# A change to a kernel

A Trainium2 kernel in raw Bass. Each change is traced through the code before it is run; then its result is given, and at the end why.

## The inputs

From the reference program:

~~~python
kernel_name = 'mk_seq_postln_d1_jaxref_r4_52b46f'
~~~

The reference program's inputs, by name, type and shape:

~~~text
L0_attn_x: float32 [4, 2048, 256]
L0_attn_Wq: float32 [256, 256]
L0_attn_bq: float32 [256]
L0_attn_Wk: float32 [256, 64]
L0_attn_bk: float32 [64]
L0_attn_Wv: float32 [256, 64]
L0_attn_bv: float32 [64]
L0_attn_Wo: float32 [256, 256]
L0_attn_bo: float32 [256]
L0_ffn_gate_w: float32 [32, 256]
L0_ffn_e_bias: float32 [32]
L0_ffn_up_w: float32 [32, 128, 256]
L0_ffn_down_w: float32 [32, 256, 128]
L0_ffn_shared_up_w: float32 [512, 256]
L0_ffn_shared_down_w: float32 [256, 512]
~~~

## The kernel

This version passes the check below. Parts that the changes do not touch are left out, as marked.

~~~python
import numpy as np
import concourse.bass as bass
from concourse import mybir
from concourse.alu_op_type import AluOpType as ALU
from contextlib import ExitStack
B, T, D = 4, 2048, 256
NH, NG, DH = 16, 4, 16
HPG = NH // NG
NE, FI, NSH = 32, 128, 512
NX = NE + NSH // FI
NGR, EPG, TOPG, TOPK = 8, 4, 4, 6
EPS = 1e-5
P = 128
C = D // P
NT = T // P
CH = 512
TPC = CH // P
NC = T // CH
QKV = D + 2 * NG * DH
QK = D + NG * DH
ROW = 64
M_ROW = 3 * DH
# ... lines 23 to 28 stand in the diff
    ACT = mybir.ActivationFunctionType
    AX = mybir.AxisListType
    ctx = ExitStack()
    with ctx:
        def sb(name, shape, dt, where=ctx):
            return where.enter_context(nc.sbuf_tensor(name, shape, dt))
        def pb(name, shape, dt, where):
            return where.enter_context(nc.psum_tensor(name, shape, dt))
        def sems(where, *names):
            return [where.enter_context(nc.semaphore(n)) for n in names]
        up_w = sb("up_w", [P, NX, C, 2, FI], f16)
        dn_w = sb("dn_w", [P, NX, 2 * D], f16)
        qkv_w = sb("qkv_w", [P, C, 2, QKV], f16)
        wo_w = sb("wo_w", [P, C, 2 * D], f16)
        gate_w = sb("gate_w", [P, C, 2, NE], f16)
        cos_t = sb("cos_t", [P, NT, DH], f32)
        sin_t = sb("sin_t", [P, NT, DH], f32)
        b_qkv = sb("b_qkv", [P, QKV], f32)
        b_o = sb("b_o", [P, D], f32)
        b_e = sb("b_e", [P, NE], f32)
        id32 = sb("id32", [P, P], f32)
        id16 = sb("id16", [P, P], f16)
        idb = sb("idb", [P, P], bf16)
        fut = sb("fut", [P, P], bf16)
        attn = sb("attn", [P, NT * D], f32)
        xhl = attn[:, :].bitcast(f16).rearrange("p (s c t) -> p s c t", s=2, c=C)
        def retire(names):
            numbers = [s.num for s in names]
            assert numbers == list(range(numbers[0], numbers[0] + len(numbers)))
            nc.all_engine_barrier(sems_to_clear=range(numbers[0], numbers[0] + len(numbers)))
        st = ExitStack()
        with st:
            w_stage = sb("w_stage", [P, 2 * NX * C * FI], f32, st)
            s_stage = sb("s_stage", [P, C * (QKV + D + NE)], f32, st)
            n_up = NX * C * FI
            qo, oo, go = 0, C * QKV, C * (QKV + D)
            s_const, s_wup, s_wdn, s_small, s_whi, s_wlo = S = sems(
# ... lines 66 to 80 left out
            def _(sp):
                sp.dma_start(s_stage[:, qo:oo], wqkv).then_inc(s_small, 16)
                sp.dma_start(s_stage[:, oo:go], wo).then_inc(s_small, 16)
                sp.dma_start(s_stage[:, go:go + C * NE], gate).then_inc(s_small, 16)
                sp.dma_start(w_stage[:, 0:n_up], up).then_inc(s_wup, 16)
                sp.dma_start(w_stage[:, n_up:2 * n_up], down).then_inc(s_wdn, 16)
                for dst, src in consts:
                    sp.dma_start(dst, src).then_inc(s_const, 16)
                sp.wait_ge(s_const, 16 * len(consts))
            @block.scalar
            def _(act):
                for s, src, scale, hi, _lo in splits:
                    act.wait_ge(s, 48 if s is s_small else 16)
                    nc.scalar.activation(hi, src, ACT.Copy, scale=scale).then_inc(s_whi, 1)
            @block.vector
            def _(dve):
                for n, (s, src, scale, hi, lo) in enumerate(splits):
                    dve.wait_ge(s_whi, n + 1)
                    nc.vector.scalar_tensor_tensor(out=lo, in0=src, scalar=scale, in1=hi,
                                                   op0=ALU.mult, op1=ALU.subtract).then_inc(s_wlo, 1)
                dve.wait_ge(s_wlo, len(splits))
            del block
            nblk = S
        retire(nblk)
        with nc.Fori(0, B) as b:
            qkv_ctx = ExitStack()
# ... lines 107 to 116 stand in the diff
                x1t = sb("x1t", [P, 2, C, T], f16, ffn_ctx)
                ct = sb("ct", [P, T], f16, ffn_ctx)
                sel_w = sb("sel_w", [P, NX, P], f16, ffn_ctx)
                route(nc, sb, pb, sems, retire, b, x, select, sel_w, attn, wo_w, b_o, gate_w, b_e, id32, id16, x1, x1t, ct)
                with nc.Fori(0, NC) as n:
                    experts(nc, sb, pb, sems, retire, b, n, up_w, dn_w, sel_w, x1, x1t, ct, out)
def w_v(ap, width):
    return ap.rearrange("p (c n) -> p c n", n=width)
def project(nc, sb, pb, sems, retire, b, xt, xhl, qkv_w, b_qkv, cos_t, sin_t, id16, qs, ks, vs):
    f32, f16 = mybir.dt.float32, mybir.dt.float16
    ACT = mybir.ActivationFunctionType
    ph = ExitStack()
    with ph:
        xs = [sb(f"xs{n}", [P, C, CH], f32, ph) for n in range(2)]
        qkv = [sb(f"qkv{n}", [P, QKV], f32, ph) for n in range(2)]
        rc = [sb(f"rc{n}", [P, QK], f32, ph) for n in range(2)]
        rs = [sb(f"rs{n}", [P, QK], f32, ph) for n in range(2)]
        rot = [sb(f"rot{n}", [P, QK], f32, ph) for n in range(2)]
        qt = [sb(f"qt{n}", [P, NH * ROW], f16, ph) for n in range(2)]
        kt = [sb(f"kt{n}", [P, NG * 2 * P], f16, ph) for n in range(2)]
# ... lines 137 to 149 stand in the diff
            return qt[n][:, :].rearrange("p (h r) -> p h r", r=ROW)
        def k_rows(n, par, at):
            return kt[n][:, :].rearrange("p (g c) -> p g c", g=NG)[:, :, par * (P + ROW) + at:par * (P + ROW) + at + DH]
        ph2 = ExitStack()
        with ph2:
            block = ph2.enter_context(nc.Block())
            @block.sync
            def _(sp):
                for c in range(NC):
                    if c >= 2:
                        sp.wait_ge(s_xlo, c - 1)
                    sp.dma_start(xs[c % 2][:, :, :], xt[bass.ds(b, 1), :, :, c * CH:(c + 1) * CH].rearrange("o p c t -> p (o c) t")
                                 ).then_inc(s_x[c % 2], 16)
            @block.tensor
            def _(pe):
                for s in range(NT + 2):
                    if s < NT:
                        i = s
                        pe.wait_ge(s_xlo, i // TPC + 1)
                        if i >= 2:
                            pe.wait_ge(s_qkv, i - 1)
                        n = 0
                        for c in range(C):
                            for xp, wp in ((0, 0), (0, 1), (1, 0)):
                                mm = nc.tensor.matmul(pj[i % 2][:, 0:QKV], xhl[:, xp, c, i * P:(i + 1) * P], qkv_w[:, c, wp, :],
                                                      start=(n == 0), stop=(n == 3 * C - 1))
                                n += 1
                        mm.then_inc(s_proj, 1)
                    if s >= 2:
                        i = s - 2
                        pe.wait_ge(s_lo, 2 * i + 2 * 1)
                        if i >= 2:
                            pe.wait_ge(s_tqe, i - 1)
                            pe.wait_ge(s_tke, i - 1)
                        for j in range(8):
                            nc.tensor.transpose(tq[i % 2][:, j * P:(j + 1) * P], qt[i % 2][:, j * P:(j + 1) * P], id16[:, :])
                        for j in range(8):
                            mm = nc.tensor.transpose(tk[i % 2][:, j * P:(j + 1) * P], kt[i % 2][:, j * P:(j + 1) * P], id16[:, :])
                        mm.then_inc(s_tr, 1)
            @block.gpsimd
            def _(pool):
                for n in range(2):
                    nc.gpsimd.memset(qt[n][:, :].bitcast(f32), 0.0)
                    nc.gpsimd.memset(kt[n][:, :].bitcast(f32), 0.0).then_inc(s_set, 1)
                pool.wait_ge(s_set, 2)
                for n in range(2):
                    for par in range(2):
# ... lines 197 to 203 stand in the diff
                        pool.wait_ge(s_rot, i - 1)
                    for o in range(2):
                        src = qkv[i % 2][:, 0:QK].rearrange("p (h d e) -> p h d e", e=2, d=DH // 2)[:, :, :, 1 - o]
                        dst = rs[i % 2][:, :].rearrange("p (h d e) -> p h d e", e=2, d=DH // 2)[:, :, :, o]
                        sn = sin_t[:, i:i + 1, :].rearrange("p o (d e) -> p o d e", e=2)[:, :, :, o].to_broadcast([P, NH + NG, DH // 2])
                        nc.gpsimd.tensor_tensor(dst, src, sn, ALU.mult).then_inc(s_rs, 1)
            @block.scalar
            def _(act):
                def split(c):
                    act.wait_ge(s_x[c % 2], 16 * (c // 2 + 1))
                    nc.scalar.activation(xhl[:, 0, :, c * CH:(c + 1) * CH], xs[c % 2][:, :, :], ACT.Copy).then_inc(s_xhi, 1)
                split(0)
                act.wait_ge(s_set, 6)
                for s in range(1, NT + 4):
                    if s % TPC == 2 and s // TPC + 1 < NC:
                        split(s // TPC + 1)
# ... lines 220 to 226 stand in the diff
                        qh = heads(rot[i % 2][:, 0:D])
                        kh = heads(rot[i % 2][:, D:QK])
                        nc.scalar.activation(q_rows(i % 2)[:, :, 0:DH], qh, ACT.Copy).then_inc(s_hi, 1)
                        nc.scalar.activation(q_rows(i % 2)[:, :, DH:2 * DH], qh, ACT.Copy).then_inc(s_hi, 1)
                        for par in range(2):
                            nc.scalar.activation(k_rows(i % 2, par, 0), kh, ACT.Copy).then_inc(s_hi, 1)
                            nc.scalar.activation(k_rows(i % 2, par, 2 * DH), kh, ACT.Copy).then_inc(s_hi, 1)
                    if s >= 4:
                        i = s - 4
                        act.wait_ge(s_tr, i + 1)
                        nc.scalar.activation(ksv[:, :, i * P:(i + 1) * P], tk[i % 2][:, :].rearrange("p (j t) -> p j t", t=P),
                                             ACT.Copy).then_inc(s_tke, 1)
            @block.vector
            def _(dve):
                def split(c):
                    dve.wait_ge(s_xhi, c + 1)
                    nc.vector.tensor_tensor(xhl[:, 1, :, c * CH:(c + 1) * CH], xs[c % 2][:, :, :],
                                            xhl[:, 0, :, c * CH:(c + 1) * CH], ALU.subtract).then_inc(s_xlo, 1)
                split(0)
                for s in range(NT + 4):
                    if s % TPC == 2 and s // TPC + 1 < NC:
                        split(s // TPC + 1)
                    if s < NT:
                        i = s
                        dve.wait_ge(s_proj, i + 1)
                        if i >= 2:
                            dve.wait_ge(s_v, i - 1)
                            dve.wait_ge(s_rs, 2 * (i - 1))
                        nc.vector.tensor_tensor(qkv[i % 2][:, :], pj[i % 2][:, 0:QKV], b_qkv[:, :], ALU.add).then_inc(s_qkv, 1)
                        dve.wait_ge(s_qkv, i + 1)
                        if i >= 2:
                            dve.wait_ge(s_rot, i - 1)
                        cs = cos_t[:, i:i + 1, :].to_broadcast([P, NH + NG, DH])
                        nc.vector.tensor_tensor(heads(rc[i % 2][:, :]), heads(qkv[i % 2][:, 0:QK]), cs, ALU.mult).then_inc(s_rc, 1)
                    if 1 <= s <= NT:
                        i = s - 1
                        dve.wait_ge(s_rs, 2 * (i + 1))
                        dve.wait_ge(s_rc, i + 1)
                        if i >= 2:
                            dve.wait_ge(s_hi, 6 * (i - 1))
                            dve.wait_ge(s_lo, 2 * (i - 1))
                        nc.vector.tensor_tensor(rot[i % 2][:, :], rc[i % 2][:, :], rs[i % 2][:, :], ALU.add).then_inc(s_rot, 1)
                    if 2 <= s < NT + 2:
                        i = s - 2
                        dve.wait_ge(s_hi, 6 * (i + 1))
                        nc.vector.tensor_tensor(q_rows(i % 2)[:, :, 2 * DH:3 * DH], heads(rot[i % 2][:, 0:D]),
                                                q_rows(i % 2)[:, :, 0:DH], ALU.subtract).then_inc(s_lo, 1)
                        kr = kt[i % 2][:, :].rearrange("p (g c) -> p g c", g=NG)
                        klo = bass.AP(kr.tensor, kr.offset + DH, [kr.ap[0], [2 * P, NG], [P + ROW, 2], [1, DH]])
                        khi = bass.AP(kr.tensor, kr.offset, [kr.ap[0], [2 * P, NG], [P + ROW, 2], [1, DH]])
                        kh = rot[i % 2][:, D:QK].rearrange("p (g o d) -> p g o d", g=NG, o=1).to_broadcast([P, NG, 2, DH])
                        nc.vector.tensor_tensor(klo, kh, khi, ALU.subtract).then_inc(s_lo, 1)
                    if s >= 4 - 1:
                        i = s - 3
                        if i < NT:
                            dve.wait_ge(s_tr, i + 1)
# ... lines 283 to 519 stand in the diff
    dve.wait_ge(s_st, n + 1)
    nc.vector.bn_aggr(mv, st).then_inc(s_mv, 1)
    dve.wait_ge(s_sd, n + 1)
    nc.vector.reciprocal(rstd, sd).then_inc(s_rs, 1)
    dve.wait_ge(s_rs, n + 1)
def route(nc, sb, pb, sems, retire, b, x, select, sel_w, attn, wo_w, b_o, gate_w, b_e, id32, id16, x1, x1t, ct):
    f32, f16 = mybir.dt.float32, mybir.dt.float16
    ACT = mybir.ActivationFunctionType
    AX = mybir.AxisListType
    ph = ExitStack()
    with ph:
        xin = sb("xin", [P, NT, D], f32, ph)
        ah = [sb(f"ah{n}", [P, D], f16, ph) for n in range(2)]
        al = [sb(f"al{n}", [P, D], f16, ph) for n in range(2)]
        y0 = [sb(f"y0{n}", [P, D], f32, ph) for n in range(2)]
# ... lines 535 to 560 left out
        (s_x, s_xb, s_at, s_ah, s_al, s_w, s_y0, s_y1, s_st, s_mv, s_sd, s_eps, s_rs, s_n, s_xt, s_xh, s_xl, s_lg, s_sig, s_r, s_c0, s_ct, s_cte, s_sel) = S = sems(
# ... lines 562 to 565 left out
        with ph2:
            block = ph2.enter_context(nc.Block())
            @block.sync
            def _(sp):
                sp.dma_start(xin[:, :, :], x[bass.ds(b, 1), :, :].rearrange("o (i p) c -> p (o i) c", p=P)).then_inc(s_x, 16)
                sp.dma_start(sel_w[:, :, :], select).then_inc(s_sel, 16)
                sp.wait_ge(s_sel, 16)
            @block.gpsimd
            def _(pool):
# ... lines 575 to 582 left out
            def _(pe):
                for s in range(NT + 4):
                    if s < NT:
# ... lines 586 to 588 left out
                        for c in range(C):
                            mm = nc.tensor.transpose(ap_[i % 2][:, c * P:(c + 1) * P], attn[:, i * D + c * P:i * D + (c + 1) * P], id32[:, :])
                        mm.then_inc(s_at, 1)
                    if 1 <= s <= NT:
# ... lines 593 to 598 left out
                        for c in range(C):
                            mm = nc.tensor.matmul(wp_[i % 2][:, 0:D], al[i % 2][:, c * P:(c + 1) * P], wo_w[:, c, 0:D],
                                                  start=False, stop=(c == C - 1))
                        mm.then_inc(s_w, 1)
                    if 3 <= s < NT + 3:
# ... lines 604 to 607 left out
                        for c in range(C):
                            mm = nc.tensor.transpose(xp_[i % 2][:, c * P:(c + 1) * P], x1[:, i * D + c * P:i * D + (c + 1) * P], id32[:, :])
                        mm.then_inc(s_xt, 1)
                    if s >= 4:
# ... lines 612 to 614 left out
                        for c in range(C):
                            for xh, wh in ((0, 0), (0, 1), (1, 0)):
                                mm = nc.tensor.matmul(lg[:, i * NE:(i + 1) * NE], x1t[:, xh, c, i * P:(i + 1) * P], gate_w[:, c, wh, :],
                                                      start=(n == 0), stop=(n == 3 * C - 1))
                                n += 1
                        mm.then_inc(s_lg, 1)
                for half in range(2):
# ... lines 622 to 624 left out
                    for n in range(8):
                        mm = nc.tensor.transpose(cp[:, n * P:(n + 1) * P], cst[:, half * 8 + n, :], id16[:, :])
                    mm.then_inc(s_lg, 1)
            @block.scalar
            def _(act):
                for s in range(NT + 4):
                    if s < NT:
# ... lines 632 to 635 left out
                        nc.scalar.activation(ah[i % 2][:, :], ap_[i % 2][:, 0:D], ACT.Copy).then_inc(s_ah, 1)
                    if 2 <= s < NT + 2:
# ... lines 638 to 641 left out
                        if i >= 2:
                            act.wait_ge(s_rs, i - 1)
                        nc.scalar.activation(sd[i % 2][:, :], mv[i % 2][:, 1:2], ACT.Sqrt, bias=eps[:, :]).then_inc(s_sd, 1)
                    if 3 <= s < NT + 3:
                        i = s - 3
                        act.wait_ge(s_xt, i + 1)
                        nc.scalar.activation(x1t[:, 0, :, i * P:(i + 1) * P], xp_[i % 2][:, 0:D].rearrange("p (c t) -> p c t", c=C),
                                             ACT.Copy).then_inc(s_xh, 1)
# ... lines 650 to 652 left out
                for half in range(2):
                    act.wait_ge(s_lg, NT + half + 1)
                    nc.scalar.activation(ct[:, half * 1024:(half + 1) * 1024], cp[:, :], ACT.Copy).then_inc(s_cte, 1)
            @block.vector
            def _(dve):
# ... lines 658 to 682 left out
                done = [0]
# ... lines 684 to 732 left out
def experts(nc, sb, pb, sems, retire, b, n, up_w, dn_w, sel_w, x1, x1t, ct, out):
    f32, f16 = mybir.dt.float32, mybir.dt.float16
    ACT = mybir.ActivationFunctionType
    NB = 3
    ph = ExitStack()
    with ph:
# ... lines 739 to 755 left out
        (s_z, s_r, s_r2, s_cb, s_h, s_hi, s_lo, s_dn, s_t0, s_t1, s_t2, s_st, s_mv, s_sd, s_eps, s_rs, s_n, s_out) = S = sems(
            ph, "e_z", "e_r", "e_r2", "e_cb", "e_h", "e_hi", "e_lo", "e_dn", "e_t0", "e_t1", "e_t2", "e_st", "e_mv", "e_sd", "e_epsd", "e_rs",
            "e_n", "e_out")
# ... lines 759 to 763 left out
        with ph2:
            block = ph2.enter_context(nc.Block())
            @block.tensor
            def _(pe):
                for s in range(NX + 2):
                    if s < NX:
# ... lines 770 to 773 left out
                        for c in range(C):
                            for xh, wh in ((0, 0), (1, 0), (0, 1)):
                                mm = nc.tensor.matmul(z[e % 2][:, :], up_w[:, e, c, wh, :], x1t[:, xh, c, cols],
                                                      start=(k == 0), stop=(k == 3 * C - 1))
                                k += 1
                        mm.then_inc(s_z, 1)
# ... lines 780 to 782 left out
                    if s >= 2:
                        e = s - 2
                        pe.wait_ge(s_lo, e + 1)
                        for k in range(TPC):
                            nc.tensor.matmul(o[k][:, :], hh[e % NB][:, k * P:(k + 1) * P], dn_w[:, e, :], start=(e == 0), stop=False)
                            mm = nc.tensor.matmul(o[k][:, 0:D], hl[e % NB][:, k * P:(k + 1) * P], dn_w[:, e, 0:D],
                                                  start=False, stop=(e == NX - 1))
                        mm.then_inc(s_dn, 1)
            @block.scalar
            def _(act):
                for s in range(NX + 1):
# ... lines 794 to 799 left out
                    if s >= 1:
# ... lines 801 to 804 left out
                        nc.scalar.activation(hh[e % NB][:, :], h[e % NB][:, :], ACT.Copy).then_inc(s_hi, 1)
                act.wait_ge(s_dn, NX)
                for k in range(TPC):
                    nc.scalar.activation(t0[k][:, :], o[k][:, D:2 * D], ACT.Copy, scale=un).then_inc(s_t0, 1)
                act.wait_ge(s_eps, 1)
                for k in range(TPC):
                    act.wait_ge(s_mv, k + 1)
                    if k >= 2:
                        act.wait_ge(s_rs, k - 1)
                    nc.scalar.activation(sd[k % 2][:, :], mv[k % 2][:, 1:2], ACT.Sqrt, bias=eps[:, :]).then_inc(s_sd, 1)
            @block.gpsimd
            def _(pool):
                nc.gpsimd.memset(eps[:, :], EPS).then_inc(s_eps, 1)
                for e in range(NX):
# ... lines 819 to 821 left out
                    nc.gpsimd.tensor_tensor(r2[e % NB][:, :], r[e % NB][:, :], r[e % NB][:, :], ALU.mult).then_inc(s_r2, 1)
            @block.vector
            def _(dve):
                for s in range(NX + 1):
                    if s < NX:
# ... lines 827 to 829 left out
                        if e >= NB:
                            dve.wait_ge(s_lo, e - NB + 1)
                        nc.vector.tensor_tensor(h[e % NB][:, :], r2[e % NB][:, :], cb[e % 2][:, :], ALU.mult).then_inc(s_h, 1)
                    if s >= 1:
                        e = s - 1
                        dve.wait_ge(s_hi, e + 1)
                        if e >= NB:
                            dve.wait_ge(s_dn, e - NB + 1)
                        nc.vector.tensor_tensor(hl[e % NB][:, :], h[e % NB][:, :], hh[e % NB][:, :], ALU.subtract).then_inc(s_lo, 1)
                for k in range(TPC):
# ... lines 840 to 842 left out
                    nc.vector.scalar_tensor_tensor(out=t1[k % 2][:, :], in0=o[k][:, 0:D], scalar=un, in1=t0[k][:, :],
                                                   op0=ALU.mult, op1=ALU.add).then_inc(s_t1, 1)
# ... lines 845 to 847 left out
                    nc.vector.tensor_tensor(t2[k % 2][:, :], t1[k % 2][:, :], x1[:, bass.ds(n * (TPC * D) + k * D, D)], ALU.add).then_inc(s_t2, 1)
                    dve.wait_ge(s_t2, k + 1)
                    norm_steps(nc, dve, t2[k % 2][:, :], st[k % 2][:, :], mv[k % 2][:, :], sd[k % 2][:, :], rstd[k % 2][:, :], s_st, s_mv, s_sd, s_rs, k)
                    nc.vector.tensor_scalar(yo[:, k, :], t2[k % 2][:, :], mv[k % 2][:, 0:1], rstd[k % 2][:, :],
                                            ALU.subtract, ALU.mult).then_inc(s_n, 1)
            @block.sync
            def _(sp):
                for k in range(TPC):
                    sp.wait_ge(s_n, k + 1)
                    sp.dma_start(outv[:, bass.ds(b * NT + n * TPC + k, 1), :], yo[:, k:k + 1, :]).then_inc(s_out, 16)
                sp.wait_ge(s_out, 16 * TPC)
        retire(S)
def kernel(**inputs):
# ... lines 861 to 864 left out
    def rows(w):
        return w.reshape(C, P, -1).transpose(1, 0, 2)
# ... lines 867 to 870 left out
    arrays = {
        "x": a["attn_x"],
        "xt": a["attn_x"].reshape(B, T, C, P).transpose(0, 3, 2, 1),
        "wqkv": rows(np.concatenate([a["attn_Wq"], a["attn_Wk"], a["attn_Wv"]], axis=1)),
        "bqkv": every(np.concatenate([a["attn_bq"], a["attn_bk"], a["attn_bv"]])),
        "wo": rows(a["attn_Wo"]),
        "bo": every(a["attn_bo"]),
        "gate": rows(a["ffn_gate_w"].T),
# ... lines 879 to 882 left out
    pos = np.arange(T, dtype=np.float32)[:, None]
    freq = np.exp(-(np.arange(0, DH, 2, dtype=np.float32) / DH) * np.log(np.float32(10000.0)))
    angle = pos * freq
    cos = np.repeat(np.cos(angle), 2, axis=1)
    sin = np.stack([-np.sin(angle), np.sin(angle)], axis=-1).reshape(T, DH)
    tiles = lambda t: t.reshape(NT, P, DH).transpose(1, 0, 2).astype(np.float32)
    select = np.zeros((P, NX, P), np.float16)
    for e in range(NX):
        select[e, e] = select[NX + e, e] = 1.0
    arrays |= {
        "rope_cos": tiles(cos), "rope_sin": tiles(sin),
        "eye32": np.eye(P, dtype=np.float32), "eye16": np.eye(P, dtype=np.float16), "eyeb": np.eye(P, dtype=ml_dtypes.bfloat16),
        "future": np.where(np.arange(P)[None, :] > np.arange(P)[:, None], -1e30, 0.0).astype(ml_dtypes.bfloat16),
        "select": select,
    }
    nc = _bacc.Bacc("TRN2", target_bir_lowering=False, num_devices=1)
    aps = {}
    for name, v in arrays.items():
# ... lines 901 to 905 stand in the diff
~~~

## The check

Each version is built for the chip and then run in the instruction-level simulator with its race detector on. The run must end, and the outputs must be finite and agree with the reference within bounds. A version can fail by a data race, a semaphore race, a deadlock, NaN or inf, wrong values, a read of memory that it has not written, or a refusal by the build. The simulator fills memory that was never written with NaN and refuses most reads of bytes that still belong to an earlier tile.

## Change 1, to the kernel above

~~~diff
--- before.py
+++ after.py
@@ -23,6 +23,7 @@
 M_ONE = 64.0
 W_UP, W_DN, W_GATE, H_SCALE = 64.0, 64.0, 16.0, 16.0
 BIG = 3.0e38
+AHEAD = (32, 56, 104, 160)
 def layer(nc, x, xt, wqkv, bqkv, wo, bo, gate, ebias, up, down, rope_cos, rope_sin,
           eye32, eye16, eyeb, future, select, out):
     f32, f16, bf16 = mybir.dt.float32, mybir.dt.float16, mybir.dt.bfloat16
@@ -107,10 +108,9 @@
             with qkv_ctx:
                 qs = sb("qs", [P, (NH // 2) * T], f16, qkv_ctx)
                 ks = sb("ks", [P, 2 * NG * T], f16, qkv_ctx)
-                vs = sb("vs", [P, NT, NG * 32], f32, qkv_ctx)
+                vs = sb("vs", [P, NT, NG * DH], f32, qkv_ctx)
                 project(nc, sb, pb, sems, retire, b, xt, xhl, qkv_w, b_qkv, cos_t, sin_t, id16, qs, ks, vs)
-                with nc.Fori(0, NG) as g:
-                    attend(nc, sb, pb, sems, retire, g, qs, ks, vs, attn, id32, id16, idb, fut)
+                attend(nc, sb, pb, sems, retire, qs, ks, vs, attn, id32, id16, idb, fut)
             ffn_ctx = ExitStack()
             with ffn_ctx:
                 x1 = sb("x1", [P, NT * D], f32, ffn_ctx)
@@ -137,13 +137,12 @@
         pj = [pb(f"pj{n}", [P, 512], f32, ph) for n in range(2)]
         tq = [pb(f"tq{n}", [P, 1024], f16, ph) for n in range(2)]
         tk = [pb(f"tk{n}", [P, 1024], f16, ph) for n in range(2)]
-        (s_x0, s_x1, s_xhi, s_xlo, s_proj, s_qkv, s_rc, s_rs, s_rot, s_hi, s_v, s_lo, s_tr, s_tqe, s_tke, s_one, s_set) = S = sems(
+        (s_x0, s_x1, s_xhi, s_xlo, s_proj, s_qkv, s_rc, s_rs, s_rot, s_hi, s_v, s_lo, s_tr, s_tqe, s_tke, s_set) = S = sems(
             ph, "p_x0", "p_x1", "p_xhi", "p_xlo", "p_proj", "p_qkv", "p_rc", "p_rs", "p_rot", "p_hi", "p_v", "p_lo",
-            "p_tr", "p_tqe", "p_tke", "p_one", "p_set")
+            "p_tr", "p_tqe", "p_tke", "p_set")
         s_x = [s_x0, s_x1]
         qsv = qs[:, :].rearrange("p (j t) -> p j t", t=T)
         ksv = ks[:, :].rearrange("p (j t) -> p j t", t=T)
-        vsv = vs[:, :, :].rearrange("p i (g c) -> p i g c", c=32)
         def heads(ap):
             return ap.rearrange("p (h d) -> p h d", d=DH)
         def q_rows(n):
@@ -197,7 +196,6 @@
                         at = par * (P + ROW) + M_ROW
                         ones = kt[n][:, :].rearrange("p (g c) -> p g c", g=NG)[:, :, at:at + 2]
                         nc.gpsimd.memset(ones, M_ONE).then_inc(s_set, 1)
-                nc.gpsimd.memset(vsv[:, :, :, DH:32], 1.0).then_inc(s_one, 1)
                 for i in range(NT):
                     pool.wait_ge(s_qkv, i + 1)
                     if i >= 2:
@@ -220,7 +218,7 @@
                     if s - 1 < NT:
                         i = s - 1
                         act.wait_ge(s_qkv, i + 1)
-                        nc.scalar.activation(vsv[:, i, :, 0:DH], heads(qkv[i % 2][:, QK:QKV]), ACT.Copy).then_inc(s_v, 1)
+                        nc.scalar.activation(vs[:, i, :], qkv[i % 2][:, QK:QKV], ACT.Copy).then_inc(s_v, 1)
                         act.wait_ge(s_rot, i + 1)
                         if i >= 2:
                             act.wait_ge(s_tr, i - 1)
@@ -283,237 +281,261 @@
                             nc.vector.tensor_copy(qsv[:, :, i * P:(i + 1) * P],
                                                   tq[i % 2][:, :].rearrange("p (j t) -> p j t", t=P)).then_inc(s_tqe, 1)
         retire(S)
-def attend(nc, sb, pb, sems, retire, g, qs, ks, vs, attn, id32, id16, idb, fut):
+def attend(nc, sb, pb, sems, retire, qs, ks, vs, attn, id32, id16, idb, fut):
     f32, f16 = mybir.dt.float32, mybir.dt.float16
     ACT = mybir.ActivationFunctionType
     AX = mybir.AxisListType
-    NP = 3
-    units, blocks = [], []
+    NP, NSC = 4, 4
+    units, done = [], []
     for J in range(NC):
-        u = []
         for tt in range(TPC):
             width = (J * TPC + tt + 1) * P
-            pieces = [(0, min(width, 1024))] + ([(1024, width - 1024)] if width > 1024 else [])
             for h in range(HPG):
-                for n, (c0, w) in enumerate(pieces):
-                    u.append((tt, h, n, c0, w, n == len(pieces) - 1))
-        units.append(u)
-        blocks.append(TPC * (J + 1))
-    def share(J, j):
-        if J + 1 >= NC:
-            return []
-        steps = max(1, blocks[J] - 2)
-        u = units[J + 1]
-        return u[len(u) * min(j, steps) // steps:len(u) * min(j + 1, steps) // steps]
+                for n in range(-(-width // CH)):
+                    w = min(CH, width - n * CH)
+                    units.append((J, tt, h, n, n * CH, w, n * CH + w == width))
+        done.append(len(units))
+    NU = len(units)
+    steps = [(J, j) for J in range(NC) for j in range(TPC * (J + 1))]
+    NK = len(steps)
+    at_start = [AHEAD[0], AHEAD[1], AHEAD[2], AHEAD[3], NU + AHEAD[0]]
+    assert all(at_start[J] >= done[J] for J in range(NC))
+    def unit_plan():
+        plan = []
+        for k, (J, j) in enumerate(steps):
+            a, z, n = at_start[J], at_start[J + 1], TPC * (J + 1)
+            lo, hi = a + (z - a) * j // n, a + (z - a) * (j + 1) // n
+            plan.append((list(range(lo, hi)), [c for c in range(2 * NC) if lo < done[c % NC] + NU * (c // NC) <= hi]))
+        return plan
+    plan = unit_plan()
+    first = at_start[0]
+    first_rows = [c for c in range(NC) if done[c] <= first]
+    n_first = len(first_rows)
+    assert sum(len(u) for u, _ in plan) == NU
     ph = ExitStack()
     with ph:
         pt = [sb(f"pt{n}", [P, HPG, CH], f32, ph) for n in range(NP)]
         vg = sb("vg", [P, NT, 32], f32, ph)
-        mxp = [sb(f"mxp{n}", [P, 2, TPC * HPG], f32, ph) for n in range(2)]
+        mxp = [sb(f"mxp{n}", [P, NC, TPC * HPG], f32, ph) for n in range(2)]
         mrow = [sb(f"mrow{n}", [P, TPC * HPG, 2], f16, ph) for n in range(2)]
+        mcol = [sb(f"mcol{n}", [P, TPC * HPG], f32, ph) for n in range(2)]
         mt = [sb(f"mt{n}", [2 * HPG, CH], f16, ph) for n in range(2)]
-        ot = [sb(f"ot{n}", [P, CH], f32, ph) for n in range(2)]
-        rec = [sb(f"rec{n}", [P, TPC, HPG], f32, ph) for n in range(2)]
-        mx = [pb(f"mx{n}", [P, 1024], f32, ph) for n in range(2)]
-        sc = [pb(f"sc{n}", [P, CH], f32, ph) for n in range(2)]
+        ot = sb("ot", [P, CH], f32, ph)
+        rec = sb("rec", [P, TPC, HPG], f32, ph)
+        mx = [pb(f"mx{n}", [P, CH], f32, ph) for n in range(2)]
+        sc = [pb(f"sc{n}", [P, CH], f32, ph) for n in range(NSC)]
         pv = pb("pv", [P, CH], f32, ph)
         misc = pb("misc", [P, 1024], f16, ph)
         misc32 = misc[:, :].bitcast(f32)
-        (s_mx, s_red, s_mrow, s_comb, s_mhi, s_mt, s_mte, s_m, s_sc, s_ex, s_msk, s_pv, s_oe, s_otr, s_on, s_rec, s_vg) = S = sems(
-            ph, "a_mx", "a_red", "a_mrow", "a_comb", "a_mhi", "a_mt", "a_mte", "a_m", "a_sc", "a_ex", "a_msk", "a_pv",
-            "a_oe", "a_otr", "a_on", "a_rec", "a_vg")
-        n_two = [0, 0, 1, 2]
+        (s_mx, s_red, s_comb, s_mhi, s_mrow, s_mt, s_mte, s_m, s_sc, s_ex, s_msk, s_pv, s_oe, s_otr, s_on, s_rec, s_vg, s_one) = S = sems(
+            ph, "a_mx", "a_red", "a_comb", "a_mhi", "a_mrow", "a_mt", "a_mte", "a_m", "a_sc", "a_ex", "a_msk", "a_pv",
+            "a_oe", "a_otr", "a_on", "a_rec", "a_vg", "a_one")
+        RED0, EX0, PV0 = len(mx), NSC, NP
         at = attn[:, :].rearrange("p (i c) -> p i c", c=D)
+        def buf(c):
+            return c % 2
         ph2 = ExitStack()
         with ph2:
             block = ph2.enter_context(nc.Block())
             @block.sync
             def _(sp):
-                for J in range(NC):
-                    sp.wait_ge(s_mte, J + 1)
+                def send(g, J, c):
+                    sp.wait_ge(s_mte, c + 1)
                     for par in range(2):
                         for q in range(2):
                             r = (par * 2 + q) * 2
-                            sp.dma_start(qs[ROW * par + M_ROW:ROW * par + M_ROW + 2, bass.ds(g * (2 * T) + q * T + J * CH, CH)],
+                            sp.dma_start(qs[ROW * par + M_ROW:ROW * par + M_ROW + 2, bass.ds(g * (2 * T) + (q * T + J * CH), CH)],
                                          mt[J % 2][r:r + 2, :]).then_inc(s_m, 16)
-                sp.wait_ge(s_m, 64 * NC)
+                with sp.Fori(0, NG) as g:
+                    for J in range(NC):
+                        send(g, J, g * NC + J)
+                sp.wait_ge(s_m, 64 * NC * NG)
             @block.tensor
             def _(pe):
-                n_mx, u_sc, n_pv, n_diag = [0], [0], [0], [0]
-                def maximum(J, unit):
-                    tt, h, _n, c0, w, last = unit
-                    k = n_mx[0]
-                    if k >= 2:
-                        pe.wait_ge(s_red, k - 1)
-                    lhsT = qs[:, bass.ds(g * (2 * T) + (h // 2) * T + (J * TPC + tt) * P, P)]
-                    for c in range(0, w, CH):
-                        cw = min(CH, w - c)
-                        diag = last and c + cw == w
-                        mm = nc.tensor.matmul(mx[k % 2][:, c:c + cw], lhsT,
-                                              ks[:, bass.ds(g * (2 * T) + (h % 2) * T + c0 + c, cw)], start=True, stop=not diag)
-                        if diag:
-                            mm = nc.tensor.matmul(mx[k % 2][:, w - P:w], idb[:, :], fut[:, :], start=False, stop=True)
+                def maximum(g, n):
+                    J, tt, h, _n, c0, w, last = units[n % NU]
+                    pe.wait_ge(s_red, g * NU + (n + 1))
+                    off = (n // NU) * 2 * T
+                    out = mx[n % 2]
+                    mm = nc.tensor.matmul(out[:, 0:w], qs[:, bass.ds(g * (2 * T) + (off + (h // 2) * T + (J * TPC + tt) * P), P)],
+                                          ks[:, bass.ds(g * (2 * T) + (off + (h % 2) * T + c0), w)], start=True, stop=not last)
+                    if last:
+                        mm = nc.tensor.matmul(out[:, w - P:w], idb[:, :], fut[:, :], start=False, stop=True)
                     mm.then_inc(s_mx, 1)
-                    n_mx[0] += 1
-                def maximum_rows(J):
-                    pe.wait_ge(s_mrow, J + 1)
-                    if J >= 1:
-                        pe.wait_ge(s_mte, J)
-                    if J >= 2:
-                        pe.wait_ge(s_on, J - 1)
+                def maximum_rows(g, c, n_out):
+                    pe.wait_ge(s_mrow, g * NC + (c + 1))
+                    pe.wait_ge(s_mte, g * NC + c)
+                    pe.wait_ge(s_on, g * NC + n_out)
                     for tt in range(TPC):
                         mm = nc.tensor.transpose(misc[0:2 * HPG, tt * P:(tt + 1) * P],
-                                                 mrow[J % 2][:, tt * HPG:(tt + 1) * HPG, :].rearrange("p a b -> p (a b)"), id16[:, :])
+                                                 mrow[buf(c)][:, tt * HPG:(tt + 1) * HPG, :].rearrange("p a b -> p (a b)"), id16[:, :])
                     mm.then_inc(s_mt, 1)
-                def scores(J, j, h):
+                def scores(g, k, h):
+                    J, j = steps[k]
                     r = max(0, j - TPC * J) * P
-                    u = u_sc[0]
-                    if u >= 2:
-                        pe.wait_ge(s_ex, u - 1)
-                    nc.tensor.matmul(sc[u % 2][:, 0:CH - r], ks[:, bass.ds(g * (2 * T) + (h % 2) * T + j * P, P)],
-                                     qs[:, bass.ds(g * (2 * T) + (h // 2) * T + J * CH + r, CH - r)],
+                    u = HPG * k + h
+                    pe.wait_ge(s_ex, g * (HPG * NK) + (u + 1))
+                    nc.tensor.matmul(sc[u % NSC][:, 0:CH - r], ks[:, bass.ds(g * (2 * T) + ((h % 2) * T + j * P), P)],
+                                     qs[:, bass.ds(g * (2 * T) + ((h // 2) * T + J * CH + r), CH - r)],
                                      start=True, stop=True).then_inc(s_sc, 1)
-                    u_sc[0] += 1
-                def values(J, j):
-                    k = n_pv[0]
+                def values(g, k):
+                    J, j = steps[k]
                     r = max(0, j - TPC * J) * P
                     if j >= TPC * J:
-                        n_diag[0] += 1
-                        pe.wait_ge(s_msk, n_diag[0])
+                        pe.wait_ge(s_msk, g * (NC * TPC) + (J * TPC + j - TPC * J + 1))
                     else:
-                        pe.wait_ge(s_ex, 4 * (k + 1))
-                    if j == 0 and J >= 1:
-                        pe.wait_ge(s_oe, J)
+                        pe.wait_ge(s_ex, g * (HPG * NK) + (EX0 + HPG * (k + 1)))
+                    if j == 0:
+                        pe.wait_ge(s_oe, g * NC + J)
                     for h in range(HPG):
                         mm = nc.tensor.matmul(pv[32 * h:32 * h + 32, r:CH], vg[:, j, :], pt[k % NP][:, h, r:CH],
-                                              start=(j == 0), stop=(j == blocks[J] - 1), tile_position=(0, 32 * h))
+                                              start=(j == 0), stop=(j == TPC * (J + 1) - 1), tile_position=(0, 32 * h))
                     mm.then_inc(s_pv, 1)
-                    n_pv[0] += 1
-                def outputs(J):
-                    pe.wait_ge(s_oe, J + 1)
-                    pe.wait_ge(s_mte, min(J + 2, NC))
-                    if J >= 1:
-                        pe.wait_ge(s_on, J)
+                def outputs(g, J, n_rows):
+                    pe.wait_ge(s_oe, g * NC + (J + 1))
+                    pe.wait_ge(s_mte, g * NC + n_rows)
+                    pe.wait_ge(s_on, g * NC + J)
                     for tt in range(TPC):
-                        mm = nc.tensor.transpose(misc32[:, tt * P:(tt + 1) * P], ot[J % 2][:, tt * P:(tt + 1) * P], id32[:, :])
+                        mm = nc.tensor.transpose(misc32[:, tt * P:(tt + 1) * P], ot[:, tt * P:(tt + 1) * P], id32[:, :])
                     mm.then_inc(s_otr, 1)
-                for unit in units[0]:
-                    maximum(0, unit)
-                maximum_rows(0)
-                pe.wait_ge(s_vg, 1)
-                before = None
-                for J in range(NC):
-                    pe.wait_ge(s_m, 64 * (J + 1))
-                    for j in range(blocks[J]):
-                        scores(J, j, 0)
-                        scores(J, j, 1)
-                        if before is not None:
-                            values(*before)
-                        before = (J, j)
-                        scores(J, j, 2)
-                        scores(J, j, 3)
-                        for unit in share(J, j):
-                            maximum(J + 1, unit)
-                        if j == blocks[J] - 2 and J + 1 < NC:
-                            maximum_rows(J + 1)
+                def group(g, more):
+                    rows, n_rows, n_out = [], n_first, 0
+                    for k, (J, j) in enumerate(steps):
+                        if j == 0:
+                            pe.wait_ge(s_m, g * (64 * NC) + 64 * (J + 1))
+                        if k == 0:
+                            pe.wait_ge(s_vg, g + 1)
+                        scores(g, k, 0)
+                        scores(g, k, 1)
+                        if k > 0:
+                            values(g, k - 1)
+                        scores(g, k, 2)
+                        scores(g, k, 3)
+                        for c in rows:
+                            maximum_rows(g, c, n_out)
+                            n_rows += 1
+                        us, rows = plan[k]
+                        if not more:
+                            us, rows = [n for n in us if n < NU], [c for c in rows if c < NC]
+                        for n in us:
+                            maximum(g, n)
                         if j == 1 and J >= 1:
-                            outputs(J - 1)
-                values(*before)
-                outputs(NC - 1)
+                            outputs(g, J - 1, n_rows)
+                            n_out += 1
+                    values(g, NK - 1)
+                    for c in rows:
+                        maximum_rows(g, c, n_out)
+                        n_rows += 1
+                    outputs(g, NC - 1, n_rows)
+                pe.sem_inc(s_pv, PV0)
+                for n in range(first):
+                    maximum(0, n)
+                for c in first_rows:
+                    maximum_rows(0, c, 0)
+                with pe.Fori(0, NG - 1) as g:
+                    group(g, True)
+                group(NG - 1, False)
             @block.scalar
             def _(act):
-                k = 0
-                def rows_out(J):
-                    act.wait_ge(s_mt, J + 1)
-                    if J >= 2:
-                        act.wait_ge(s_m, 64 * (J - 1))
-                    nc.scalar.activation(mt[J % 2][:, :], misc[0:2 * HPG, 0:CH], ACT.Copy).then_inc(s_mte, 1)
-                def output_out(J, k):
-                    act.wait_ge(s_pv, k)
-                    if J >= 2:
-                        act.wait_ge(s_otr, J - 1)
-                    nc.scalar.activation(ot[J % 2][:, :], pv[:, :], ACT.Copy).then_inc(s_oe, 1)
-                rows_out(0)
-                for J in range(NC):
-                    for j in range(blocks[J]):
+                def rows_out(g, c):
+                    act.wait_ge(s_mt, g * NC + (c + 1))
+                    if c >= 2:
+                        act.wait_ge(s_m, g * (64 * NC) + 64 * (c - 1))
+                    nc.scalar.activation(mt[buf(c)][:, :], misc[0:2 * HPG, 0:CH], ACT.Copy).then_inc(s_mte, 1)
+                def output_out(g, J):
+                    act.wait_ge(s_pv, g * NK + (PV0 + TPC * (J + 1) * (J + 2) // 2))
+                    act.wait_ge(s_otr, g * NC + J)
+                    nc.scalar.activation(ot[:, :], pv[:, :], ACT.Copy).then_inc(s_oe, 1)
+                def group(g, more):
+                    rows = []
+                    for k, (J, j) in enumerate(steps):
                         r = max(0, j - TPC * J) * P
-                        if k >= NP:
-                            act.wait_ge(s_pv, k - NP + 1)
+                        act.wait_ge(s_pv, g * NK + (k + 1))
                         for h in range(HPG):
-                            u = 4 * k + h
-                            act.wait_ge(s_sc, u + 1)
-                            nc.scalar.activation(pt[k % NP][:, h, r:CH], sc[u % 2][:, 0:CH - r], ACT.Exp,
+                            u = HPG * k + h
+                            act.wait_ge(s_sc, g * (HPG * NK) + (u + 1))
+                            nc.scalar.activation(pt[k % NP][:, h, r:CH], sc[u % NSC][:, 0:CH - r], ACT.Exp,
                                                  scale=DH ** -0.5).then_inc(s_ex, 1)
                             if h == 1 and j == 0 and J >= 1:
-                                output_out(J - 1, k)
-                        k += 1
-                        if j == blocks[J] - 2 and J + 1 < NC:
-                            rows_out(J + 1)
-                output_out(NC - 1, k)
+                                output_out(g, J - 1)
+                        for c in rows:
+                            rows_out(g, c)
+                        rows = [c for c in plan[k][1] if more or c < NC]
+                    for c in rows:
+                        rows_out(g, c)
+                    output_out(g, NC - 1)
+                act.sem_inc(s_ex, EX0)
+                for c in first_rows:
+                    rows_out(0, c)
+                with act.Fori(0, NG - 1) as g:
+                    group(g, True)
+                group(NG - 1, False)
             @block.gpsimd
             def _(pool):
-                vv = vs[:, :, :]
-                nc.gpsimd.tensor_copy(vg[:, :, :], vs[:, :, bass.ds(g * 32, 32)]).then_inc(s_vg, 1)
-                k = 0
-                for J in range(NC):
-                    for j in range(blocks[J]):
+                nc.gpsimd.memset(vg[:, :, DH:32], 1.0).then_inc(s_one, 1)
+                with pool.Fori(0, NG) as g:
+                    pool.wait_ge(s_pv, g * NK + PV0)
+                    nc.gpsimd.tensor_copy(vg[:, :, 0:DH], vs[:, :, bass.ds(g * DH, DH)]).then_inc(s_vg, 1)
+                    for k, (J, j) in enumerate(steps):
                         if j >= TPC * J:
                             r = (j - TPC * J) * P
-                            pool.wait_ge(s_ex, 4 * (k + 1))
+                            pool.wait_ge(s_ex, g * (HPG * NK) + (EX0 + HPG * (k + 1)))
                             dg = pt[k % NP][:, :, r:r + P]
                             nc.gpsimd.affine_select(out=dg, in_=dg, compare_op=ALU.is_ge, fill=0.0, base=0,
                                                     pattern=[[0, HPG], [1, P]], channel_multiplier=-1).then_inc(s_msk, 1)
-                        k += 1
             @block.vector
             def _(dve):
-                n_red = [0]
-                def reduce(J, unit):
-                    tt, h, n, _c0, w, _last = unit
-                    k = n_red[0]
-                    dve.wait_ge(s_mx, k + 1)
-                    if J >= 2:
-                        dve.wait_ge(s_mrow, J - 1)
+                def reduce(g, n):
+                    J, tt, h, piece, _c0, w, _last = units[n % NU]
+                    c = J + NC * (n // NU)
+                    dve.wait_ge(s_mx, g * NU + (n + 1))
+                    if c >= 2:
+                        dve.wait_ge(s_mrow, g * NC + (c - 1))
                     col = tt * HPG + (h % 2) * 2 + h // 2
-                    nc.vector.reduce_max(mxp[J % 2][:, n, col:col + 1], mx[k % 2][:, 0:w], AX.X).then_inc(s_red, 1)
-                    n_red[0] += 1
-                def rows(J):
-                    dve.wait_ge(s_red, n_red[0])
-                    m = mxp[J % 2][:, 0, :]
-                    if len(units[J]) > TPC * HPG:
-                        c = len(units[J]) // HPG - TPC
-                        a = (TPC - c) * HPG
-                        nc.vector.tensor_tensor(mxp[J % 2][:, 0, a:], mxp[J % 2][:, 0, a:], mxp[J % 2][:, 1, a:],
-                                                ALU.max).then_inc(s_comb, 1)
-                        dve.wait_ge(s_comb, n_two[J])
-                    if J >= 2:
-                        dve.wait_ge(s_mt, J - 1)
-                    nc.vector.tensor_scalar(mrow[J % 2][:, :, 0], m, -1.0 / M_ONE, None, ALU.mult).then_inc(s_mhi, 1)
-                    dve.wait_ge(s_mhi, J + 1)
-                    nc.vector.scalar_tensor_tensor(out=mrow[J % 2][:, :, 1], in0=m, scalar=-1.0 / M_ONE, in1=mrow[J % 2][:, :, 0],
+                    nc.vector.reduce_max(mxp[J % 2][:, piece, col:col + 1], mx[n % 2][:, 0:w], AX.X).then_inc(s_red, 1)
+                def rows(g, c):
+                    J = c % NC
+                    dve.wait_ge(s_red, g * NU + (RED0 + NU * (c // NC) + done[J]))
+                    if c >= 2:
+                        dve.wait_ge(s_mrow, g * NC + (c - 1))
+                        dve.wait_ge(s_mt, g * NC + (c - 1))
+                    m = mcol[J % 2]
+                    nc.vector.reduce_max(m[:, :], mxp[J % 2][:, 0:J + 1, :].rearrange("p n c -> p c n"), AX.X).then_inc(s_comb, 1)
+                    dve.wait_ge(s_comb, g * NC + (c + 1))
+                    nc.vector.tensor_scalar(mrow[J % 2][:, :, 0], m[:, :], -1.0 / M_ONE, None, ALU.mult).then_inc(s_mhi, 1)
+                    dve.wait_ge(s_mhi, g * NC + (c + 1))
+                    nc.vector.scalar_tensor_tensor(out=mrow[J % 2][:, :, 1], in0=m[:, :], scalar=-1.0 / M_ONE, in1=mrow[J % 2][:, :, 0],
                                                    op0=ALU.mult, op1=ALU.subtract).then_inc(s_mrow, 1)
-                def divide(J):
-                    dve.wait_ge(s_otr, J + 1)
-                    if J >= 2:
-                        dve.wait_ge(s_on, J - 1)
+                def divide(g, J):
+                    dve.wait_ge(s_otr, g * NC + (J + 1))
+                    dve.wait_ge(s_on, g * NC + J)
                     o = misc32.rearrange("p (t h c) -> p t h c", h=HPG, c=32)
-                    nc.vector.reciprocal(rec[J % 2][:, :, :], o[:, :, :, DH]).then_inc(s_rec, 1)
-                    dve.wait_ge(s_rec, J + 1)
+                    nc.vector.reciprocal(rec[:, :, :], o[:, :, :, DH]).then_inc(s_rec, 1)
+                    dve.wait_ge(s_rec, g * NC + (J + 1))
                     dst = at[:, J * TPC:(J + 1) * TPC, bass.ds(g * (HPG * DH), HPG * DH)].rearrange("p t (h d) -> p t h d", d=DH)
                     nc.vector.tensor_tensor(dst, o[:, :, :, 0:DH],
-                                            rec[J % 2][:, :, :].rearrange("p t (h o) -> p t h o", o=1).to_broadcast([P, TPC, HPG, DH]),
+                                            rec[:, :, :].rearrange("p t (h o) -> p t h o", o=1).to_broadcast([P, TPC, HPG, DH]),
                                             ALU.mult).then_inc(s_on, 1)
-                for unit in units[0]:
-                    reduce(0, unit)
-                rows(0)
-                for J in range(NC):
-                    for j in range(blocks[J]):
-                        for unit in share(J, j):
-                            reduce(J + 1, unit)
-                        if j == blocks[J] - 2 and J + 1 < NC:
-                            rows(J + 1)
+                def group(g, more):
+                    for k, (J, j) in enumerate(steps):
+                        us, rs = plan[k]
+                        for n in us:
+                            if more or n < NU:
+                                reduce(g, n)
+                        for c in rs:
+                            if more or c < NC:
+                                rows(g, c)
                         if j == 1 and J >= 1:
-                            divide(J - 1)
-                divide(NC - 1)
+                            divide(g, J - 1)
+                    divide(g, NC - 1)
+                dve.sem_inc(s_red, RED0)
+                for n in range(first):
+                    reduce(0, n)
+                for c in first_rows:
+                    rows(0, c)
+                with dve.Fori(0, NG - 1) as g:
+                    group(g, True)
+                group(NG - 1, False)
         retire(S)
 def norm_steps(nc, dve, y, st, mv, sd, rstd, s_st, s_mv, s_sd, s_rs, n):
     nc.vector.bn_stats(st, y).then_inc(s_st, 1)
@@ -901,5 +923,6 @@
         arrays[name] = v = np.ascontiguousarray(v)
         aps[name] = nc.dram_tensor(name, v.shape, mybir.dt.from_np(v.dtype), kind="ExternalInput").ap()
     aps["out"] = nc.dram_tensor("out", (B, T, D), mybir.dt.float32, kind="ExternalOutput").ap()
+    nc.disable_value_cache = True
     layer(nc, **aps)
     return _run(nc, [arrays], core_ids=[0]).results[0]["out"]
~~~

### Trace

1. Hunks in order.
   - `AHEAD = (32, 56, 104, 160)` is new.
   - `vs` shrinks from `NG * 32` to `NG * DH`, and the outer `Fori` over g goes away.
   - `project` loses `s_one`, `vsv` and the ones memset. The V copy now writes `vs[:, i, :]`.
   - `attend` is rewritten. It gets a static `plan` of maximum units per step, `pt` x4, `sc` x4 banks, `mx` x2 banks of 512, single `ot` and `rec`, and new `mcol`. Each engine loops over g, semaphore waits carry g, and three semaphores are preset by `sem_inc`.
   - `nc.disable_value_cache = True` is set before `layer`.

2. `project`. `qkv[i % 2][:, QK:QKV]` is [128, 64] and `vs[:, i, :]` is [128, 64], so the shapes agree. Every printed line of `project` was searched for `s_one` or `vsv`; none is left.

3. Space, in bytes per partition.
   - Weights and constants: 36864 + 36864 + 3072 + 2048 + 256 + 2048 + 1536 + 1024 + 128 + 512 + 3·256 + 16384 = 101504.
   - `qs` and `ks` are 32768 each and `vs` is 4096, giving 171136.
   - `attend`: `pt` 32768, `vg` 2048, `mxp` 512, `mrow` 128, `mcol` 128, `mt` 2048, `ot` 2048, `rec` 64, giving 210880.
   - The Trainium skill's SBUF page puts the usable size near 208 KiB, 212992. It fits by about 2,000.
   - PSUM: 2 + 4 + 1 + 1 = 8 banks, exactly full.

4. Constants of the plan. For J = 0..3 the piece counts are 1, 2, 3, 4, over 16 (tt, h) pairs. So the units are 16, 32, 48, 64, `done = [16, 48, 96, 160]` and `NU = 160`. `steps` has 4 + 8 + 12 + 16 = 40 entries. `at_start = [32, 56, 104, 160, 192]`. The assertion `at_start[J] >= done[J]` reads 32≥16, 56≥48, 104≥96, 160≥160, and it holds. The units in the plan sum to 192 − 32 = 160, so the other assertion holds. `first_rows = [0]`, `n_first = 1`.

5. Where each row entry falls.
   - c=1 (48): J=0 spans 32, 38, 44, 50, 56, so it is at k=2.
   - c=2 (96): J=1 steps by 6, and 92..98 is j=6, k=10.
   - c=3 (160): J=2, j=11 has lo = 104 + 56·11//12 = 155 and hi = 160. 155 < 160 <= 160, so it is at k=23, the last step of J=2. J=3, j=0 has lo = 160, which is not below 160, so c=3 is listed nowhere else.
   - c=4 (176): J=3 steps by 2, and 174..176 is j=7, k=31.

6. Presets. `maximum` waits `s_red >= n + 1` with preset 2, so reduce n−2 is done and `mx[n % 2]` is free. `scores` waits `s_ex >= u + 1` with preset 4, so exp u−4 has read `sc[u % 4]`. Exp waits `s_pv >= k + 1` with preset 4, so values k−4 is done with `pt`. NU, 160 and 40 divide by 2, 4 and 4, so the slots stay aligned across groups. Each preset is made by the engine that makes the other increments of that semaphore.

7. `vg`. Does PE read the ones columns unordered, since nobody waits for `s_one`? The copy that raises `s_vg` follows the memset on Pool. By the Trainium skill's GPSIMD page a core starts the next instruction after its own share of the last, and completion needs all eight cores, so `s_vg >= 1` covers the memset. Rewriting in group g waits `s_pv >= 40g + 4`, which is every `values` of the group before.

8. `mcol[1]` and `mrow[1]` at c=1 of a later group have no `c >= 2` wait. Their last users were row 3 of the previous group. PE waited `s_mte >= g*NC + 4` in `maximum_rows(g, 4)`, which follows row 3's transposes and their `s_mrow` wait. DVE's later `s_mx` waits come after that. Ordered through PE.

9. Now the order on PE around rows. In `group`, each step runs: `if j == 0: pe.wait_ge(s_m, g * (64 * NC) + 64 * (J + 1))`, the scores, `values`, more scores, then `for c in rows: maximum_rows(g, c, n_out)`, and only then `us, rows = plan[k]`. So a row listed at step k is transposed at step k+1, after that step's `s_m` wait and scores. Question: does each row's transpose precede the wait that needs its DMA?
   - J=1: c=1 is listed at k=2 and transposed at k=3. The wait for 128 is at k=4. In time.
   - J=2: c=2 is listed at k=10 and transposed at k=11. The wait for 192 is at k=12. In time.
   - J=3: c=3 is listed at k=23 and transposed at k=24. Step 24 is (3, 0), and its first instruction waits `s_m >= 256`. The transpose of row 3 stands after that wait on the same queue.

10. Can anything else bring `s_m` to 256 in g=0? Only `send` raises it, four DMAs of 16 each per row. Rows 0, 1 and 2 give 192. The fourth send begins with `sp.wait_ge(s_mte, c + 1)` with c=3, so `s_mte >= 4`. `s_mte` is raised only by `rows_out`. Its fourth call waits `act.wait_ge(s_mt, g * NC + (c + 1))`, 4, and `s_mt` is raised only by the last transpose in `maximum_rows`. Its fourth call is the one behind PE's wait. ACT cannot help: at k=24 it waits for `s_sc >= 97`, from scores that PE has not issued. DVE finishes reduce up to unit 159 and `rows(0, 3)`, then waits for `s_mx` of unit 160. The cycle PE → SP → ACT → PE is closed.

11. Is it reached in the first group? Steps 0 to 23 were checked for an earlier stop. `outputs(0, 0)` at (1, 1) has `n_rows = 2` and needs `s_mte >= 2`, from `rows_out(1)` at ACT step 3. It needs `s_oe >= 1`, from ACT step (1, 0) once `s_pv` is 8, after values(3) on PE in step 4. `divide` then gets `s_otr`. `outputs(0, 1)` at (2, 1) has `n_rows = 3`, and row 2 went out at k=11. Nothing stops sooner. PE's reordering of weight loads does not issue MATMULs past a wait, since the Trainium skill's TensorE page keeps MATMULs in program order.

12. Weighing: the other accesses close. The g-dependent waits and the per-engine `Fori` depend on builder behaviour not printed, a small doubt about refusal. The stop at step (3, 0) does not depend on timing: `AHEAD[3]` equals `done[3]`, so row 3 completes in the last step before J=3, while its transpose is deferred one step past the wait that needs it. The forecast is a deadlock in the first group of the first batch, on every schedule.

Verdict before the run: it deadlocks (chance of passing: 3 in 100).

### Result

The version deadlocked.

~~~text
DeadlockException: Deadlock detected!
simulate(): machine quiescent with 7 timeline(s) still parked — deadlock:
  Core 0: SP waits for ACT, ACT waits for PE, PE waits for SP.
  The program has branches, so an instruction said to be still to come may never run.
  Core 0: SP is stuck at I-18251 (FusedRegOps, just before kernel.py:347): a_mte (Sem128) is 3 and must be >= 4. ACT I-9919 (Activation, kernel.py:444) adds 1 on each pass of its loop, and ACT is stuck in that loop at I-10668; 7 more instructions would add to it.
  Core 0: ACT is stuck at I-10668 (Activation, kernel.py:457): a_sc (Sem130) is 96 and must be >= 97. PE I-1471 (Matmult, kernel.py:378) adds 1 on each pass of its loop, and PE is stuck in that loop at I-18939; 319 more instructions would add to it.
  Core 0: PE is stuck at I-18939 (FusedRegOps, just before kernel.py:378): a_m (Sem129) is 192 and must be >= 256. SP I-1189 (DMACopy, kernel.py:347) adds 16 on each pass of its loop, and SP is stuck in that loop at I-18251; 15 more instructions would add to it.
  Core 0: DVE is stuck at I-19748 (FusedRegOps, just before kernel.py:495): a_mx (Sem122) is 160 and must be >= 161. PE I-1348 (Matmult, kernel.py:363) adds 1 on each pass of its loop, and PE is stuck in that loop at I-18939; 319 more instructions would add to it.
  Core 0: PL is stuck at I-11645 (TensorScalarAffineSelect, kernel.py:484): a_ex (Sem131) is 100 and must be >= 152. ACT I-9917 (EventSemaphore, just before kernel.py:444) adds 4 on each pass of its loop, and ACT is stuck in that loop at I-10668; 320 more instructions would add to it.
~~~

## Trying a fix

Steps 9 and 10 found this. PE's `a_m` 192 of 256 is step 24's wait; SP's `a_mte` 3 of 4 is row 3's send; ACT's `a_sc` 96 of 97 closes the cycle. Row 3 must be listed by k=22, which a larger `AHEAD[3]` supplies.

~~~diff
--- before.py
+++ after.py
@@ -24,5 +24,5 @@
 W_UP, W_DN, W_GATE, H_SCALE = 64.0, 64.0, 16.0, 16.0
 BIG = 3.0e38
-AHEAD = (32, 56, 104, 160)
+AHEAD = (32, 56, 104, 168)
 def layer(nc, x, xt, wqkv, bqkv, wo, bo, gate, ebias, up, down, rope_cos, rope_sin,
           eye32, eye16, eyeb, future, select, out):
~~~

J=2 now spans 104 to 168. Step j=10 covers units 157 to 161, so row 3 is listed at k=22 and transposed at k=23, before the wait for 256. Row 4 moves to k=29, still after row 3. The plan still sums to 160, and the next group's early units find `mxp[0]` free since row 2. No allocation grows. What remains is a second fault in later groups, which the first run never reached; a pass is likely. Chance of passing: 87 in 100.

The patched version passed the check.

The run confirms that the patched version ends with right values in the simulator; it was not run on a chip. The patch cures the fault: row 3 is listed at k = 22 and transposed ahead of the wait. It gives up some of the planned spread, since units 160 to 167 move from J=3 into J=2. The assertion `at_start[J] >= done[J]` would still accept 160 and could be tightened.

## Why change 1 failed

The rule comes from the code: since `for c in rows` runs one step after listing, a row of J = 1, 2 or 3 must be listed no later than the step before the last of the preceding J. A row listed in a group's last step is still transposed before the next group, by the `for c in rows` after the loop. Before the change, `maximum_rows(J + 1)` stood in step `blocks[J] - 2` itself, and `share` finished its units by then. A chip would hang too (not run): the Trainium skill's hang page names unsatisfiable waits as a cause.

The trace in hindsight. The forecast of a deadlock was right, and steps 9 to 11 decided it; their numbers agree with the code, and the semaphore values with the message. The doubt in step 12 about a refusal by the build is settled, since the program ran. The values fit group 0, though the message does not print the batch. What steps 6 to 8 say of later groups was not reached in the failing run; the patched version leaves those lines alone and passed the check.

To carry over. When a software-pipelined schedule defers work by one step, check each phase boundary: an item listed in the last step before it, and not flushed at the boundary, must not be what the next phase's first wait, on the same queue, depends on.
